# A change to a kernel

A Trainium2 kernel in raw Bass. Each change is traced through the code before it is run; then its result is given, and at the end why.

## The inputs

From the reference program:

~~~python
kernel_name = 'mk_flamingo_gated_d2_seqx_r4_ec4d10'
~~~

The reference program's inputs, by name, type and shape:

~~~text
x: float32 [4, 1024, 256]
ctx_1024: float32 [4, 77, 256]
mask_BxSxS2_bk0: bool [4, 1024, 77]
mask_1x1xSxS2_bk0: bool [1, 1, 1024, 77]
g_xattn: float32 [2]
g_ffn: float32 [2]
L0_xattn_Wq: float32 [256, 256]
L0_xattn_Wk: float32 [256, 256]
L0_xattn_Wv: float32 [256, 256]
L0_ffn_A: float32 [6, 100, 16]
L0_ffn_B: float32 [6, 16, 256]
L0_ffn_w_gate: float32 [256, 6]
L0_ffn_wt_w: float32 [256, 256]
L0_ffn_wt_b: float32 [256]
L0_ffn_wd_w: float32 [256, 256]
L0_ffn_wd_b: float32 [256]
L0_ffn_scale: float32 [1]
L1_xattn_Wv: float32 [16, 16]
L1_xattn_Wk: float32 [16, 16]
L1_xattn_Wq: float32 [16, 16]
L1_xattn_Wo: float32 [256, 256]
L1_xattn_bo: float32 [256]
L1_ffn_g_info: float32 [12, 2, 256]
L1_ffn_W_qkv: float32 [256, 768]
L1_ffn_W_proj: float32 [256, 256]
L1_ffn_b_proj: float32 [256]
~~~

## The kernel

This version passes the check below. Parts that the changes do not touch are left out, as marked.

~~~python
from contextlib import ExitStack
import numpy as np
import concourse.bass as bass
from concourse import mybir
F32 = mybir.dt.float32
BF16 = mybir.dt.bfloat16
U8 = mybir.dt.uint8
ALU = mybir.AluOpType
ACT = mybir.ActivationFunctionType
AX = mybir.AxisListType.X
B, S, C = 4, 1024, 256
KX = 77
H, D = 16, 16
E, L, R = 6, 100, 16
REG = 5
P = 128
T = B * S
NT = T // P
NC = T // 512
TB = S // P
# ... lines 21 to 27 left out
def build_program(nc, ins, out):
    ctx = ExitStack()
    with ctx:
# ... lines 31 to 34 left out
        X = sb("X", [P, NT, C])
# ... lines 36 to 39 left out
        XNT = R1[:, :].rearrange("p (j t) -> p j t", j=2)
        XN = sb("XN", [P, 2, 4, C])
        stats = sb("stats", [P, NT, 6])
        mv = sb("mv", [P, NT, 2])
        rstd = sb("rstd", [P, NT])
        mhalf = sb("mhalf", [P, NT])
        identF = sb("identF", [P, P])
# ... lines 47 to 49 left out
        ps = ctx.enter_context(nc.psum_tensor("ps", [P, 4096], F32))
        def bank(i, n=1):
            return ps[:, 512 * i:512 * (i + n)]
# ... lines 53 to 70 left out
        ballg, wtT, wdT = wa(0, 204, 2), wa(204, 512, 2), wa(716, 512, 2)
        ballT, wg = ballg[:, :, 0:96], ballg[:, :, 96:102]
        AT, A1x = wa(1228, 100), wa(1328, 98)
        BW = sb("BW", [P, C])
        BWt = sb("BWt", [P, 2, 97])
        wo1 = sb("wo1", [P, 2, C])
        wproj = sb("wproj", [P, 2, C])
        bo1 = sb("bo1", [P, C])
        bp2 = sb("bp2", [P, C])
# ... lines 80 to 90 left out
        s_ks = sem("setup_product")
        s_ksc = sem("setup_copied")
        s_st = sem("stats_done")
        s_ag = sem("aggregated")
# ... lines 95 to 97 left out
        s_xt = sem("chunk_transpose_copied")
# ... lines 99 to 115 left out
        s_e0 = sem("probs0")
# ... lines 117 to 119 left out
        s_x1 = sem("x1_added")
        NB16 = E * R
        OH96 = R3f[:, 0:1568].bitcast(BF16).rearrange("p (i n) -> p i n", i=NT)
        attn = R3f[:, 1568:4768].rearrange("p (i l) -> p i l", i=NT)
        OHT = R4[0:98, 0:2048].bitcast(BF16)
        ysel = R2f[0:NB16, 0:4096]
        yg = R2f[0:NB16 + E, 0:4096]
# ... lines 127 to 132 left out
        eq6 = small[:, 64:256].rearrange("p (i e) -> p i e", e=E)
# ... lines 134 to 139 left out
        s_wf = sem("ffn0_weights_loaded")
        s_fc = sem("ffn0_constants")
        s_xg = sem("gated_ln_added")
        s_gl = sem("gate_logits")
# ... lines 144 to 146 left out
        s_y = sem("y_product")
        s_yc = sem("y_copied")
# ... lines 149 to 165 left out
        XP = nc.dram_tensor("x_parts", (3, C, T), BF16).ap()
        KXP = nc.dram_tensor("ctx_key_parts", (3, C, B * KX), BF16).ap()
# ... lines 168 to 186 left out
        On = R1[:, :].rearrange("p (i c) -> p i c", i=NT)
# ... lines 188 to 239 left out
        QP = nc.dram_tensor("q_parts", (3, B * C, S), BF16).ap()
        KP = nc.dram_tensor("k_parts", (3, B * C, S), BF16).ap()
# ... lines 242 to 247 left out
        V2 = R3[:, :].rearrange("p (u k n) -> p u k n", u=UNITS, k=TB)
# ... lines 249 to 256 left out
        VST = [R5[:, 1024 * n:1024 * n + 1024].rearrange("p (k j d) -> p k j d", k=TB, j=4) for n in range(2)]
# ... lines 258 to 272 left out
        PnT = W[:, 1024:2048].rearrange("p (k n) -> p k n", k=TB)
# ... lines 274 to 404 left out
        USERS = [("score", n) for n in range(4 * SHIFT)]
# ... lines 406 to 424 left out
        def _(sp):
            def load_x(b):
                sp.dma_start(X[:, TB * b:TB * b + TB, :],
# ... lines 428 to 438 left out
            sp.dma_start(wg, ins["w_gate"].rearrange("(j p) n -> p j n", p=P)).then_inc(s_wf, 16)
            sp.dma_start(ballT, ins["ballT"].rearrange("(j p) n -> p j n", p=P)).then_inc(s_wf, 16)
            sp.dma_start(wtT, ins["wtT"].rearrange("(j p) n -> p j n", p=P)).then_inc(s_wf, 16)
            sp.dma_start(wdT, ins["wdT"].rearrange("(j p) n -> p j n", p=P)).then_inc(s_wf, 16)
            sp.dma_start(AT[0:NB16, :], ins["AT"]).then_inc(s_wf, 16)
            sp.wait_ge(s_fc, 2)
            sp.dma_start(A1x[1:L, 0:NB16], ins["A1"][1:L, :]).then_inc(s_wf, 16)
            sp.dma_start(BWt[:, :, 96], ins["wt_b"].rearrange("(j p) -> p j", p=P),
                         allow_slow_non_contiguous=True).then_inc(s_wf, 16)
            sp.dma_start(BW[97:98, :], ins["wd_b"].rearrange("(a n) -> a n", a=1)).then_inc(s_wf, 16)
            sp.dma_start(fscale, ins["scale"].rearrange("(a n) -> a n", a=1).to_broadcast([P, 1])).then_inc(s_wf, 16)
            sp.dma_start(wo1[:, :, :], ins["wo1T"].rearrange("(j p) n -> p j n", p=P)).then_inc(s_w1, 16)
            sp.dma_start(wproj[:, :, :], ins["wproj"].rearrange("(j p) n -> p j n", p=P)).then_inc(s_w1, 16)
            sp.dma_start(bo1[:, :], ins["bo1"].rearrange("(a n) -> a n", a=1).to_broadcast([P, C])).then_inc(s_w1, 16)
            sp.dma_start(bp2[:, :], ins["bproj"].rearrange("(a n) -> a n", a=1).to_broadcast([P, C])).then_inc(s_w1, 16)
# ... lines 454 to 499 left out
            def write_qk(dst, c, filled, written):
                rows = slice(C * (c // 2), C * (c // 2) + C)
# ... lines 502 to 555 left out
            for k in (2, 0, 1, 3):
                for b in range(B):
                    row = TB * (B * k + b)
                    sp.dma_start(CR[k, b].rearrange("g (i n) -> i g n", n=P),
                                 clsT[row:row + TB].unsqueeze(1).to_broadcast([TB, 4, P])
# ... lines 561 to 609 left out
            def store_out(c):
                sp.wait_ge(s_x3, NC + c + 1)
                sp.dma_start(out[c // 2].rearrange("(i p) c -> p i c", p=P)[:, 4 * (c % 2):4 * (c % 2) + 4, :],
                             X[:, 4 * c:4 * c + 4, :]).then_inc(s_out, 16)
# ... lines 614 to 649 left out
        def _(pool):
            pool.memset(identF[:, :], 0.0).then_inc(s_const, 1)
# ... lines 652 to 655 left out
            pool.affine_select(out=identF[:, :], in_=identF[:, :], compare_op=ALU.not_equal, fill=1.0,
                               base=0, pattern=[[-1, P]], channel_multiplier=1).then_inc(s_const, 1)
            pool.wait_ge(s_const, 5)
            pool.tensor_copy(identB[:, :], identF[:, :]).then_inc(s_const, 1)
# ... lines 660 to 664 left out
            def ln_rstd(k, batches=range(B)):
                for b in batches:
                    v = slice(TB * b, TB * b + TB)
                    pool.wait_ge(s_ag, B * k + b + 1)
                    pool.tensor_scalar(rstd[:, v], mv[:, v, 1], LN_EPS, None, ALU.add).then_inc(s_rs, 1)
# ... lines 670 to 675 left out
            for e in range(E):
                pool.memset(wtie[:, e:e + 1], float(E - e)).then_inc(s_fc, 1)
            ln_rstd(1)
            pool.wait_ge(s_fc, 2 + E)
            pool.wait_ge(s_wf, 16 * 9)
            pool.tensor_scalar(AT[0:NB16, :], AT[0:NB16, :], C ** -0.5, None, ALU.mult).then_inc(s_fc, 1)
            pool.memset(tiny, TINY).then_inc(s_v1m, 1)
            pool.wait_ge(s_y, NC)
            pool.wait_ge(s_ks, 9)
# ... lines 685 to 737 left out
            for m in range(2 * UNITS):
# ... lines 739 to 745 left out
                if m in (20, 23, 26, 29):
                    b = (m - 20) // 3
                    pool.wait_ge(s_xn, NC * 2 + 2 * b + 2)
                    xs = X[:, TB * b:TB * b + TB, :]
                    pool.tensor_tensor(xs, xs, bo1[:, :].unsqueeze(1).to_broadcast([P, TB, C]), ALU.add).then_inc(s_xb, 1)
# ... lines 751 to 761 left out
            for b in range(B):
                pool.memset(regm[0:REG, TB * b:TB * b + 1], 1.0).then_inc(s_c2, 1)
# ... lines 764 to 783 left out
            pool.wait_ge(s_vf, NC)
            def stage_values(u, j):
                pool.tensor_copy(VST[j][:, :, :, 0:D].unsqueeze(1),
                                 V2[:, bass.ds(u, 1)].rearrange("p u k (j d) -> p u k j d", j=4)).then_inc(s_vst, 1)
            for j in range(2):
                stage_values(j, j)
            pool.wait_ge(s_vst, 2)
            pool.wait_ge(s_qp, 3 * NC)
            for j in range(2):
                pool.memset(KST[j][NEG_ROW:MAX_ROW + 1], 1.0).then_inc(s_one, 1)
                pool.wait_ge(s_one, j + 1)
            pool.wait_ge(s_gb, 2)
            pool.wait_ge(s_xn, 4 * NC)
            for b in range(B):
                xs = X[:, TB * b:TB * b + TB, :]
                pool.tensor_tensor(xs, xs, bp2[:, :].unsqueeze(1).to_broadcast([P, TB, C]), ALU.add).then_inc(s_xb, 1)
            def divide_out(k, half):
                pool.wait_ge(s_od2[half], 80 * (2 * k + 2))
                pool.wait_ge(s_dd2[half], 48 * (k + 1))
                o = OT2[:, k % 2, k // 2, 512 * half:512 * half + 512]
                pool.tensor_tensor(o, o, Den2[half], ALU.mult).then_inc(s_nd2, 1)
            for u in range(UNITS):
                if u >= 3 and u % 2 == 1:
                    for half in range(2):
                        divide_out((u - 3) // 2, half)
                if u + 2 < UNITS:
                    pool.wait_ge(s_pv2, 2 + 16 * (u + 1))
                    stage_values(u + 2, u % 2)
            for half in range(2):
                divide_out(UNITS // 2 - 1, half)
        @block.scalar
        def _(act):
            for n, (dst, i, rows, cols) in enumerate(
                    [(kT0[:, j, :], 4 + j, P, 308) for j in range(2)]
                    + [(KW0[:, j, :], 6 + j, P, 308) for j in range(2)]):
                act.wait_ge(s_ks, n + 1)
                act.copy(dst, bank(i)[0:rows, 0:cols]).then_inc(s_ksc, 1)
# ... lines 821 to 828 stand in the diff
                    then(c)
            def probs0(b):
                act.wait_ge(s_nb0, 3 * b + 3)
                act.activation(P0[:, b, :], bank(4 + 2 * (b % 2), 2)[0:KX, :], ACT.Exp, bias=nb0[:, b:b + 1],
                               scale=1.0 / 16, accum_out=den0[:, b:b + 1]).then_inc(s_e0, 1)
            def beside_copies(c):
                if c == 1:
                    act.wait_ge(s_g, 32)
                    act.activation(gates[:, :], graw, ACT.Tanh).then_inc(s_gt, 1)
                    act.preload_act_table_set("natural_log_exp_and_others")
# ... lines 839 to 855 stand in the diff
            act.wait_ge(s_k1, 2)
            act.copy(kpart[:, 0], bank(2, 2).rearrange("p (j n) -> p j n", j=2)[:, :, 0:308]).then_inc(s_k1c, 1)
            for c in range(NC):
                act.wait_ge(s_ot, c + 1)
                act.copy(OHT[:, 512 * c:512 * c + 512], bank(4 + c % 2)[0:98, :]).then_inc(s_otc, 1)
            for c in range(NC):
                act.wait_ge(s_am, c + 1)
                for i in range(4):
                    ex = act.activation(attn[:, 4 * c + i, :], bank(4 + c % 2)[:, L * i:L * i + L], ACT.Exp,
                                        bias=amx[:, 4 * c + i, :])
                ex.then_inc(s_ae, 1)
            for c in range(NC):
                act.wait_ge(s_at, c + 1)
                act.copy(aT[:, 512 * c:512 * c + 512], bank(6 + c % 2)[0:L, :]).then_inc(s_atc, 1)
            act.wait_ge(s_atc, NC)
            def exponential(c):
                act.wait_ge(s_dl, c + 1)
                if c >= 3:
                    act.wait_ge(s_x2, c - 2)
                act.activation(comb[:, c % 3], bank(2 * (c % 2), 2), ACT.Exp, scale=fscale).then_inc(s_de, 1)
            def zero_factor(c):
                act.wait_ge(s_de, c + 1)
                if c >= 2:
                    act.wait_ge(s_z2, c - 1)
                act.activation(zfix[c % 2], comb[:, c % 3], ACT.Relu, bias=tiny, scale=-(2.0 ** 127)).then_inc(s_z1, 1)
            def log(c):
                act.wait_ge(s_z2, c + 1)
                act.activation(comb[:, c % 3], comb[:, c % 3], ACT.Ln).then_inc(s_ln, 1)
            def part_h(n, src):
                c = n // 2
                act.wait_ge(s_tr, NC * 2 + half_place(n) + 1)
                if c in (2, 3):
                    act.wait_ge(s_dl, NC)
                elif c >= 4:
                    act.wait_ge(s_pw[c % 2], 16 * (c // 2))
                act.copy(parts_of(c)[:, 0, n % 2], src).then_inc(s_ph, 1)
            def part_m(n):
                act.wait_ge(s_pr, half_place(n) + 1)
                act.copy(parts_of(n // 2)[:, 1, n % 2], xres[:, n // 2 % 2, n % 2]).then_inc(s_pm, 1)
# ... lines 895 to 912 left out
            for j in range(2):
                act.copy(V1a[:, :, 8 * j:8 * j + 8, 0:D],
# ... lines 915 to 920 left out
            def stage_rows1(m):
# ... lines 922 to 924 left out
                act.copy(mrow1[:, m % 2], bank(2)[SR:SR1, :]).then_inc(s_mrs, 1)
            def copy_out1(m):
# ... lines 927 to 929 left out
                act.copy(Oe[:, m % 2], bank(7)).then_inc(s_oc, 1)
# ... lines 931 to 949 left out
            for c in range(NC):
# ... lines 951 to 953 left out
                act.copy(OnT[:, c % 2], bank(2 * (c % 2), 2).rearrange("p (j t) -> p j t", j=2)).then_inc(s_onc, 1)
            def transpose_copy(c):
                act.wait_ge(s_tr, NC * 4 + c + 1)
                act.copy(XNT3[:, :, 512 * c:512 * c + 512],
                         bank(4, 2).rearrange("p (j t) -> p j t", j=2)).then_inc(s_xt, 1)
            def copy_sums(c):
# ... lines 960 to 962 left out
                act.copy(sums, bank(0)).then_inc(s_smc, 1)
            transpose_copy(0)
            for c in range(NC):
# ... lines 966 to 971 left out
                act.copy(PB2[:, c % 2, 0], q).then_inc(s_qh, 1)
# ... lines 973 to 979 left out
                act.copy(PB2[:, c % 2, 1], resQ[:, c % 2]).then_inc(s_qm, 1)
            for c in range(NC):
# ... lines 982 to 986 left out
                act.copy(PB2[:, c % 2, 0], k_pair(c).rearrange("p (j t) -> p j t", j=2)).then_inc(s_kh, 1)
# ... lines 988 to 990 left out
                act.copy(PB2[:, c % 2, 1], resK).then_inc(s_km, 1)
# ... lines 992 to 995 left out
            for b in range(B):
# ... lines 997 to 1004 left out
                act.copy(PnT, bank(6, 2).rearrange("p (k n) -> p k n", k=TB)).then_inc(s_rpc, 1)
# ... lines 1006 to 1015 left out
            def copy_out2(u, half):
# ... lines 1017 to 1019 left out
                act.copy(Oe2[:, half, :], bank(7)).then_inc(s_oe2, 1)
# ... lines 1021 to 1037 left out
        def _(pe):
# ... lines 1039 to 1043 left out
            for j in range(2):
                for i in range(2):
                    mm = pe.matmul(bank(4 + j)[:, 0:308], wk0[:, i, P * j:P * j + P], ctxT[:, i, :],
                                   start=(i == 0), stop=(i == 1))
                mm.then_inc(s_ks, 1)
            pe.wait_ge(s_ksc, 2)
            for j in range(2):
                for i in range(2):
                    mm = pe.matmul(bank(6 + j)[:, 0:308], wq0[:, i, P * j:P * j + P], kT0[:, i, :],
                                   start=(i == 0), stop=(i == 1))
                mm.then_inc(s_ks, 1)
            for n in range(2):
                for b in (2 * n, 2 * n + 1):
                    for i in range(2):
                        mm = pe.matmul(bank(4 + n)[0:KX, C * (b % 2):C * (b % 2) + C],
                                       ctxT[:, i, KX * b:KX * b + KX], wv0[:, i, :],
                                       start=(i == 0 and b % 2 == 0), stop=(i == 1), skip_group_check=True)
                mm.then_inc(s_ks, 1)
            def ln_transposes(k, then=lambda c: None, chunks=range(NC)):
                pe.wait_ge(s_const, 8)
                for c in chunks:
                    pe.wait_ge(s_xn, NC * k + c + 1)
                    if NC * k + c >= 2:
                        pe.wait_ge(s_xt, NC * k + c - 1)
                    for j in range(2):
                        for i in range(4):
                            mm = pe.transpose(bank(2 * (c % 2) + j)[:, P * i:P * i + P],
                                              ln_chunk_buf(c)[:, i, P * j:P * j + P], identF[:, :])
                    mm.then_inc(s_tr, 1)
                    then(c)
            def scores0(b):
                pe.wait_ge(s_xt, 2 * b + 2)
                if b < 2:
                    pe.wait_ge(s_ksc, 6)
                else:
                    pe.wait_ge(s_e0, b - 1)
                for q in range(2):
                    for i in range(2):
                        mm = pe.matmul(bank(4 + 2 * (b % 2) + q)[0:KX, :], KW0[:, i, KX * b:KX * b + KX],
# ... lines 1083 to 1088 stand in the diff
                    pe.wait_ge(s_xt, 6)
                if b == 1:
                    scores0(2)
                    pe.wait_ge(s_x1, 4)
                    ln_transposes(0, chunks=range(6, NC))
# ... lines 1094 to 1143 stand in the diff
            pe.wait_ge(s_bd, 3)
            pe.wait_ge(s_xt, 2 * NC)
            for j in range(2):
                mm = pe.matmul(bank(j)[:, 0:308], bd[:, 1, :], ctxT[:, j, :], start=True, stop=True)
            mm.then_inc(s_k1, 1)
            pe.wait_ge(s_k1c, 1)
            for j in range(2):
                mm = pe.matmul(bank(2 + j)[:, 0:308], bd[:, 2, :], k1T[:, j, :], start=True, stop=True)
            mm.then_inc(s_k1, 1)
            pe.wait_ge(s_gc, 7)
            for c in range(NC):
                if c >= 2:
                    pe.wait_ge(s_otc, c - 1)
                for i in range(4):
                    mm = pe.matmul(bank(4 + c % 2)[0:98, P * i:P * i + P], OH96[:, 4 * c + i, :], identB[:, :],
                                   start=True, stop=True)
                mm.then_inc(s_ot, 1)
            pe.wait_ge(s_otc, NC)
            def token_products(c, i, first):
                t = 512 * c + P * i
                o = bank(2 * (c % 2) + i // 2)[:, C * (i % 2):C * (i % 2) + C]
                if first:
                    for j in range(2):
                        pe.matmul(o, XNT[:, j, t:t + P], wdT[:, j, :], start=(i % 2 == 0 and j == 0), stop=False,
                                  skip_group_check=True)
                    return
                mm = pe.matmul(o, usel[:, t:t + P], BW[0:98, :], start=(c >= 2 and i % 2 == 0), stop=(c < 2),
                               skip_group_check=True)
                if c >= 2:
                    for j in range(2):
                        mm = pe.matmul(o, XNT[:, j, t:t + P], wdT[:, j, :], start=False, stop=(j == 1),
                                       skip_group_check=True)
                return mm
            pe.wait_ge(s_fc, 3 + E)
            for c in range(NC):
                pe.wait_ge(s_ys, c + 1)
                if c >= 2:
                    pe.wait_ge(s_ae, c - 1)
                for i in range(4):
                    t = 512 * c + P * i
                    mm = pe.matmul(bank(4 + c % 2)[:, L * i:L * i + L], ysel[:, t:t + P], AT[0:NB16, :],
                                   start=(i == 0), stop=True, skip_group_check=True)
# ... lines 1186 to 1189 left out
            for c in range(NC):
# ... lines 1191 to 1193 left out
                for i in range(4):
                    mm = pe.transpose(bank(6 + c % 2)[0:L, P * i:P * i + P], attn[:, 4 * c + i, :], identF[:, :])
# ... lines 1196 to 1204 left out
            def transpose_half(n, dst):
                pe.wait_ge(s_xn, NC * 2 + n // 2 + 1)
                for i in range(4):
                    mm = pe.transpose(dst[:, P * i:P * i + P],
                                      ln_chunk_buf(n // 2)[:, i, P * (n % 2):P * (n % 2) + P], identF[:, :])
# ... lines 1210 to 1223 left out
            for j in range(2):
                for b in range(B):
                    mm = pe.matmul(bank(j)[0:KX, P * b:P * b + P], ctxT[:, j, KX * b:KX * b + KX], bd[:, 0, :],
                                   start=(b == 0), stop=True, skip_group_check=True)
# ... lines 1228 to 1240 left out
            def max_product1(u, qs):
                b, hg = u // 4, u % 4
                pe.wait_ge(s_xs[u % 3], 16 * STACK_DMAS * (u // 3 + 1))
                for q in qs:
# ... lines 1245 to 1248 left out
                    pe.matmul(o, mb1[:, P * q:P * q + P], I4, start=True, stop=False, skip_group_check=True)
                    for j in range(4):
                        mm = pe.matmul(o[:, KX * j:KX * j + KX], Xs[u % 3][0:SR, j, P * q:P * q + P],
                                       K1s[0:SR, 4 * hg + j, KX * b:KX * b + KX], start=False, stop=True,
                                       skip_group_check=True)
# ... lines 1254 to 1290 left out
            def out_transposes1(m):
# ... lines 1292 to 1294 left out
                for i in range(4):
                    mm = pe.transpose(bank(3)[:, P * i:P * i + P], Oe[:, m % 2, P * i:P * i + P], identF[:, :])
# ... lines 1297 to 1313 left out
            def transposes1(c):
                if c >= 2:
                    pe.wait_ge(s_onc, c - 1)
                for j in range(2):
                    for i in range(4):
                        mm = pe.transpose(bank(2 * (c % 2) + j)[:, P * i:P * i + P],
                                          On[:, 4 * c + i, P * j:P * j + P], identF[:, :])
# ... lines 1321 to 1325 left out
            for c in range(NC):
# ... lines 1327 to 1333 left out
                for i in range(4):
                    o = bank(4 + 2 * (c % 2) + i // 2)[:, C * (i % 2):C * (i % 2) + C]
                    for j in range(2):
                        mm = pe.matmul(o, OnT[:, c % 2, j, P * i:P * i + P], wo1[:, j, :],
                                       start=(i % 2 == 0 and j == 0), stop=(j == 1), skip_group_check=True)
                mm.then_inc(s_wo, 1)
            def transposes3(c):
# ... lines 1341 to 1343 left out
                else:
                    pe.wait_ge(s_xt, NC * 2 + c)
                for j in range(2):
                    for i in range(4):
                        mm = pe.transpose(bank(4 + j)[:, P * i:P * i + P],
                                          ln_chunk_buf(c)[:, i, P * j:P * j + P], identF[:, :])
# ... lines 1350 to 1361 left out
            def sim_transposes(c):
# ... lines 1363 to 1365 left out
                for i in range(4):
                    mm = pe.transpose(bank(1)[:, P * i:P * i + P], sums[:, P * i:P * i + P], identF[:, :])
                mm.then_inc(s_smt, 1)
            def projection(o, kind, c):
                for j in range(2):
                    for i in range(2):
                        mm = pe.matmul(o[:, 512 * j:512 * j + 512],
                                       wqkv[:, i, C * kind + P * j:C * kind + P * j + P],
                                       XNT3[:, i, 512 * c:512 * c + 512], start=(i == 0), stop=(i == 1))
                mm.then_inc(s_qp, 1)
            def value_projection(c):
                for i in range(4):
                    for j in range(2):
                        mm = pe.matmul(bank(6 + i // 2)[:, C * (i % 2):C * (i % 2) + C],
                                       XNT3[:, j, 512 * c + P * i:512 * c + P * i + P], wqkv[:, j, 2 * C:3 * C],
                                       start=(i % 2 == 0 and j == 0), stop=(j == 1), skip_group_check=True)
# ... lines 1382 to 1393 left out
            def register_transposes(b):
# ... lines 1395 to 1399 left out
                for k in range(TB):
                    mm = pe.transpose(bank(6 + k // 4)[:, P * (k % 4):P * (k % 4) + P], Pn[:, P * k:P * k + P],
                                      identF[:, :])
                mm.then_inc(s_rpt, 1)
            def register_values(b):
                pe.wait_ge(s_rpc, b + 1)
                for k in range(TB):
                    for j in range(2):
                        mm = pe.matmul(bank(6)[64 * j:64 * j + 64, 0:P], PnT[:, k, 64 * j:64 * j + 64],
                                       V2[:, 4 * b + 2 * j:4 * b + 2 * j + 2, k, :],
                                       start=(k == 0), stop=(k == TB - 1))
# ... lines 1411 to 1420 left out
            for c in range(NC):
                if c + 1 < NC:
                    transposes3(c + 1)
                pe.wait_ge(s_xt, NC * 2 + c + 1)
# ... lines 1425 to 1433 left out
            for c in range(NC):
                if c >= 2:
                    pe.wait_ge(s_krs, c - 1)
                else:
                    pe.wait_ge(s_xt, NC * 3)
# ... lines 1439 to 1454 left out
                if c == 3:
                    pe.wait_ge(s_sc2, 9)
                    pe.transpose(bank(0)[0:2, 0:P], mm2, identF[:, :]).then_inc(s_cp, 1)
# ... lines 1458 to 1460 left out
                if c == 5:
                    pe.wait_ge(s_sc2, CLS_DONE - 1)
                    pe.transpose(bank(0)[:, 0:P], cls.rearrange("p k i -> p (k i)"), identF[:, :]).then_inc(s_cp, 1)
# ... lines 1464 to 1468 left out
            def take_third(what, n):
                place = PLACE[what, n]
                if place >= 3:
                    before, i = USERS[place - 3]
                    pe.wait_ge(s_sfree if before == "score" else s_bfree, i + 1)
# ... lines 1474 to 1482 left out
            def max_rows(o, half):
                pe.transpose(o[0:16, 0:P], MX[:, half].rearrange("p j q -> p (j q)"), identF[:, :]).then_inc(s_turn, 1)
            def values2(u, s, j):
# ... lines 1486 to 1489 left out
                for h in range(4):
                    mm = pe.matmul(bank(7)[32 * h:32 * h + 32, :], VST[j][:, k, h, :], PR[:, s % 2, h, :],
                                   start=(k == 0), stop=(k == TB - 1))
# ... lines 1493 to 1540 left out
            def project2(i):
# ... lines 1542 to 1552 left out
                o = bank(2 * (c % 2) + q // 2)[:, C * (q % 2):C * (q % 2) + C]
                for j in range(2):
                    mm = pe.matmul(o, OT2[:, j, c // 2, 512 * (c % 2) + P * q:512 * (c % 2) + P * q + P],
                                   wproj[:, j, :], start=(q % 2 == 0 and j == 0), stop=(j == 1),
                                   skip_group_check=True)
                if q == 3:
                    mm.then_inc(s_wo, 1)
            pe.sem_inc(s_pv2, 2)
            n = 0
            for what, arg in PROLOGUE:
                if what == "register scores":
                    register_scores(arg)
                elif what == "register transposes":
                    register_transposes(arg)
                elif what == "register values":
                    register_values(arg)
                elif what == "register sum":
                    register_sum(arg)
                else:
                    if n == 0:
                        pe.wait_ge(s_krs, NC)
                        pe.wait_ge(s_mst[0], 16 * MSTACK_DMAS)
                    if what == "tile":
                        max_tile(n, arg, 0)
                    else:
                        o = take_pair(n)
                        pe.wait_ge(s_tfree, 16)
                        max_rows(o, arg)
                    n += 1
            pe.wait_ge(s_one, 2)
            pe.wait_ge(s_stk[0], 16 * STACK2_DMAS)
            pe.wait_ge(s_row[0], 16)
            pe.wait_ge(s_rgn, B)
            for i in range(4 * SHIFT):
                scores2(0, i // 4, i % 4, 0)
                if i < LEAD:
                    max_tile(n + i, 32 - LEAD + i, 0)
            pe.wait_ge(s_vst, 1)
            for s in range(SHIFT - 1):
                values2(0, s, 0)
            for u in range(UNITS):
                body_pe(u, u % 2, (u + 1) // 2 + 1, last=u + 1 == UNITS)
            for i in range(14, NT):
# ... lines 1596 to 1612 stand in the diff
                    if NC * k + c >= 2:
                        before = (0, NC, 2 * NC, 4 * NC)[k]
                        halves = 4 if c in (2, 3) else 2 * (c - 1)
                        dve.wait_ge(s_tr, before + (halves if k == 2 and c >= 2 else c - 1))
                    if k == 1 and c >= 2:
                        dve.wait_ge(s_xg, c - 1)
                    for i in range(4):
                        ins_ = dve.tensor_scalar(ln_chunk_buf(c)[:, i, :], X[:, 4 * c + i, :],
                                                 mv[:, 4 * c + i, 0:1], rstd[:, 4 * c + i:4 * c + i + 1],
                                                 ALU.subtract, ALU.mult)
                    ins_.then_inc(s_xn, 1)
                    then(c)
            def stats0(b):
                dve.wait_ge(s_x[b], 16)
                for i in range(TB * b, TB * b + TB):
                    dve.bn_stats(stats[:, i, :], X[:, i, :]).then_inc(s_st, 1)
                for i in range(TB * b, TB * b + TB):
                    dve.wait_ge(s_st, i + 1)
                    ins_ = dve.bn_aggr(mv[:, i, :], stats[:, i, :])
                ins_.then_inc(s_ag, 1)
            def maximum0(b):
                sc = bank(4 + 2 * (b % 2), 2)[0:KX, :]
                dve.wait_ge(s_s0, b + 1)
                dve.copy_predicated(sc, M0[:, b, :], masked.to_broadcast([KX, S])).then_inc(s_nb0, 1)
                dve.wait_ge(s_nb0, 3 * b + 1)
                dve.tensor_reduce(mx0[:, b:b + 1], sc, AX, ALU.max).then_inc(s_nb0, 1)
                dve.wait_ge(s_nb0, 3 * b + 2)
                dve.tensor_scalar(nb0[:, b:b + 1], mx0[:, b:b + 1], -1.0 / 16, None, ALU.mult).then_inc(s_nb0, 1)
            def scale_values0(b):
                dve.wait_ge(s_e0, b + 1)
                dve.reciprocal(rd0[:, b:b + 1], den0[:, b:b + 1]).then_inc(s_rd0, 1)
                dve.wait_ge(s_rd0, b + 1)
                dve.tensor_scalar(V0s[:, b, :], V0[:, b, :], rd0[:, b:b + 1], gates[0:KX, 0:1],
                                  ALU.mult, ALU.mult).then_inc(s_v0, 1)
            stats0(0)
            stats0(1)
            ln_chunks(0, range(2), lambda c: None)
            stats0(2)
            stats0(3)
            ln_chunks(0, range(2, 4), lambda c: None)
            dve.wait_ge(s_const, 8)
            dve.wait_ge(s_m0, 64)
            dve.wait_ge(s_gt, 1)
            maximum0(0)
            ln_chunks(0, range(4, 6), lambda c: None)
# ... lines 1658 to 1681 stand in the diff
                                  w16[:, i, :].unsqueeze(1).to_broadcast([P, 8, 16]),
                                  blk[:, :].unsqueeze(2).to_broadcast([P, 8, 16]), ALU.mult).then_inc(s_bd, 1)
            G = bank(7)[:, 0:E * NT].rearrange("p (i e) -> p i e", e=E)
            dve.wait_ge(s_fc, 2 + E)
            dve.wait_ge(s_gl, NC)
            dve.tensor_reduce(gmx, G, AX, ALU.max).then_inc(s_gc, 1)
            dve.wait_ge(s_gc, 1)
            dve.tensor_tensor(eq6, G, gmx.unsqueeze(2).to_broadcast([P, NT, E]), ALU.is_equal).then_inc(s_gc, 1)
            dve.wait_ge(s_gc, 2)
            dve.tensor_tensor(eq6, eq6, wtie.unsqueeze(1).to_broadcast([P, NT, E]), ALU.mult).then_inc(s_gc, 1)
            dve.wait_ge(s_gc, 3)
            dve.tensor_reduce(gm2, eq6, AX, ALU.max).then_inc(s_gc, 1)
            dve.wait_ge(s_gc, 4)
            dve.tensor_tensor(eq6, eq6, gm2.unsqueeze(2).to_broadcast([P, NT, E]), ALU.is_equal).then_inc(s_gc, 1)
            dve.wait_ge(s_gc, 5)
            dve.tensor_copy(OH96[:, :, 0:NB16].rearrange("p i (e r) -> p i e r", e=E),
                            eq6.unsqueeze(3).to_broadcast([P, NT, E, R])).then_inc(s_gc, 1)
            dve.memset(OH96[:, :, NB16:98], 1.0).then_inc(s_gc, 1)
            for c in range(NC):
                dve.wait_ge(s_otc, c + 1)
                v = slice(512 * c, 512 * c + 512)
                dve.tensor_tensor(ysel[:, v], ysel[:, v], OHT[0:NB16, v], ALU.mult).then_inc(s_ys, 1)
            dve.wait_ge(s_k1c, 2)
            dve.tensor_tensor(kr1, bank(2, 2).rearrange("p (j n) -> p j n", j=2)[:, :, 0:308], kpart[:, 0],
                              ALU.subtract).then_inc(s_kr, 1)
            dve.wait_ge(s_kr, 1)
            dve.tensor_copy(kpart[:, 1], kr1).then_inc(s_kr, 1)
            dve.wait_ge(s_kr, 2)
            dve.tensor_tensor(kr1, kr1, kpart[:, 1], ALU.subtract).then_inc(s_kr, 1)
            dve.wait_ge(s_kr, 3)
            dve.tensor_copy(kpart[:, 2], kr1).then_inc(s_kr, 2)
            def attn_sum(c):
                v = slice(4 * c, 4 * c + 4)
                dve.wait_ge(s_ae, c + 1)
                dve.tensor_reduce(asum[:, v, :], attn[:, v, :], AX, ALU.add).then_inc(s_as, 1)
                dve.wait_ge(s_as, c + 1)
                dve.reciprocal(arec[:, v, :], asum[:, v, :]).then_inc(s_ar, 1)
# ... lines 1719 to 1733 left out
            def add_log(c):
                xs = X[:, 4 * c:4 * c + 4, :].rearrange("p i n -> p (i n)")
                dve.wait_ge(s_ln, c + 1)
                dve.scalar_tensor_tensor(xs, comb[:, c % 3], gates[:, 2:3], xs, ALU.mult, ALU.add).then_inc(s_x2, 1)
            def stats2(b):
                dve.wait_ge(s_x2, 2 * b + 2)
                for i in range(TB * b, TB * b + TB):
                    dve.bn_stats(stats[:, i, :], X[:, i, :]).then_inc(s_st, 1)
                for i in range(TB * b, TB * b + TB):
                    dve.wait_ge(s_st, NT * 2 + i + 1)
                    ins_ = dve.bn_aggr(mv[:, i, :], stats[:, i, :])
                ins_.then_inc(s_ag, 1)
# ... lines 1746 to 1760 left out
            ln_chunks(2, [0, 1], lambda c: None)
# ... lines 1762 to 1771 left out
            ln_chunks(2, [2], lambda c: None)
            add_zero_factor(7)
            add_log(6)
            ln_chunks(2, [3], lambda c: None)
# ... lines 1776 to 1790 left out
            def normalise1(m):
# ... lines 1792 to 1799 left out
                dst = On[:, TB * b + 4 * q:TB * b + 4 * q + 4, 64 * hg:64 * hg + 64]
# ... lines 1801 to 1807 left out
            for m in range(2 * UNITS):
# ... lines 1809 to 1811 left out
                if m in CHUNKS:
                    ln_chunks(2, [CHUNKS[m]], lambda c: None)
# ... lines 1814 to 1829 left out
            def x3_batch(b):
                for c in (2 * b, 2 * b + 1):
                    dve.wait_ge(s_wo, c + 1)
                    dve.wait_ge(s_xb, b + 1)
                    xs = X[:, 4 * c:4 * c + 4, :]
# ... lines 1835 to 1837 left out
            def stats3(tiles):
                for i in tiles:
                    dve.bn_stats(stats[:, i, :], X[:, i, :]).then_inc(s_st, 1)
            def aggregate3(b):
                for i in range(TB * b, TB * b + TB):
                    dve.wait_ge(s_st, NT * 3 + i + 1)
                    ins_ = dve.bn_aggr(mv[:, i, :], stats[:, i, :])
                ins_.then_inc(s_ag, 1)
            for b in range(B):
                x3_batch(b)
                if b + 1 < B:
                    stats3(range(TB * b, TB * b + TB))
# ... lines 1850 to 1856 left out
                if b == 2:
                    ln_chunks(3, range(2), lambda c: None)
# ... lines 1859 to 1864 left out
            for c in range(NC):
                if c + 2 < NC:
                    ln_chunks(3, [c + 2], lambda c: None)
# ... lines 1868 to 1877 left out
                if c < 2:
                    stats3(range(NT - TB + 4 * c, NT - TB + 4 * c + 4))
# ... lines 1880 to 1884 left out
            def link(ins_, wait=True):
                ch[0] += 1
                ins_.then_inc(s_sc2, 1)
                if wait:
                    dve.wait_ge(s_sc2, ch[0])
            def class_chain(c):
# ... lines 1891 to 1906 left out
                if c == 3:
                    dve.wait_ge(s_cp, 1)
                    link(dve.tensor_reduce(mmr, bank(0)[0:2, 0:P], AX, ALU.max))
                    link(dve.tensor_scalar(mmd, identF[0:2, 0:2], mmr, None, ALU.mult))
# ... lines 1911 to 2026 left out
            def x4_chunk(c):
                dve.wait_ge(s_wo, NC + c + 1)
                dve.wait_ge(s_xb, B + c // 2 + 1)
                xs = X[:, 4 * c:4 * c + 4, :]
# ... lines 2031 to 2048 left out
def kernel(**inputs):
# ... lines 2050 to 2054 left out
    lay = {
        "x": i["x"],
        "ctxT": i["ctx_1024"].transpose(2, 0, 1).reshape(C, B * KX),
# ... lines 2058 to 2065 left out
        "ballT": i["L0_ffn_B"].transpose(2, 0, 1).reshape(C, E * R),
        "AT": i["L0_ffn_A"].transpose(0, 2, 1).reshape(E * R, L),
        "A1": i["L0_ffn_A"].transpose(1, 0, 2).reshape(L, E * R),
        "wtT": i["L0_ffn_wt_w"].T,
        "wt_b": i["L0_ffn_wt_b"],
        "wdT": i["L0_ffn_wd_w"].T,
# ... lines 2072 to 2089 left out
    out = nc.dram_tensor("out_0", (B, S, C), F32, kind="ExternalOutput").ap()
# ... lines 2091 to 2093 left out
~~~

## The check

Each version is built for the chip and then run in the instruction-level simulator with its race detector on. The run must end, and the outputs must be finite and agree with the reference within bounds. A version can fail by a data race, a semaphore race, a deadlock, NaN or inf, wrong values, a read of memory that it has not written, or a refusal by the build. The simulator fills memory that was never written with NaN and refuses most reads of bytes that still belong to an earlier tile.

## Change 1, to the kernel above

~~~diff
--- before.py
+++ after.py
@@ -821,8 +821,8 @@
             for n in range(2):
                 act.wait_ge(s_ks, 5 + n)
                 act.copy(V0[:, 2 * n:2 * n + 2, :], bank(4 + n)[0:KX, :].rearrange("p (b n) -> p b n", b=2)).then_inc(s_ksc, 1)
-            def ln_copy(k, then=lambda c: None):
-                for c in range(NC):
+            def ln_copy(k, then=lambda c: None, chunks=range(NC)):
+                for c in chunks:
                     act.wait_ge(s_tr, NC * k + c + 1)
                     act.copy(XNT[:, :, 512 * c:512 * c + 512],
                              bank(2 * (c % 2), 2).rearrange("p (j t) -> p j t", j=2)).then_inc(s_xt, 1)
@@ -839,17 +839,19 @@
                 if c in (3, 5):
                     probs0((c - 3) // 2)
             ln_copy(0, beside_copies)
-            for b in range(2, B):
-                probs0(b)
-            for j in range(2):
-                act.wait_ge(s_ks, 6 + j + 1)
-                act.copy(BWt[:, j, 0:NB16], bank(4 + j)[:, 0:NB16]).then_inc(s_ksc, 1)
-            act.wait_ge(s_ks, 6 + 3)
-            act.copy(BW[0:97, :], bank(6)[0:97, 0:C]).then_inc(s_ksc, 1)
             def y_copy(c):
                 act.wait_ge(s_y, c + 1)
                 act.copy(yg[:, 512 * c:512 * c + 512], bank(5 + c % 2)[0:NB16 + E, :]).then_inc(s_yc, 1)
-            ln_copy(1, lambda c: y_copy(c - 1) if c >= 1 else None)
+            probs0(2)
+            ln_copy(1, chunks=range(2))
+            probs0(3)
+            y_copy(0)
+            act.wait_ge(s_ks, 6 + 2)
+            act.copy(BWt[:, :, 0:NB16], bank(4)[:, 0:2 * NB16].rearrange("p (j n) -> p j n", j=2)).then_inc(s_ksc, 2)
+            act.wait_ge(s_ks, 6 + 3)
+            act.copy(BW[0:97, :], bank(4)[0:97, C:2 * C]).then_inc(s_ksc, 1)
+            y_copy(1)
+            ln_copy(1, lambda c: y_copy(c - 1) if c >= 3 else None, range(2, NC))
             y_copy(NC - 1)
             act.wait_ge(s_k1, 1)
             act.copy(k1T, bank(0, 2).rearrange("p (j n) -> p j n", j=2)[:, :, 0:308]).then_inc(s_k1c, 1)
@@ -1083,6 +1085,34 @@
                                        XNT[:, i, S * b + 512 * q:S * b + 512 * q + 512],
                                        start=(i == 0), stop=(i == 1))
                 mm.then_inc(s_s0, 1)
+            def y_and_gates(c):
+                pe.wait_ge(s_xt, NC + c + 1)
+                if c >= 2:
+                    pe.wait_ge(s_yc, c - 1)
+                else:
+                    pe.wait_ge(s_wf, 16 * 9)
+                    pe.wait_ge(s_e0, 3 + c)
+                for j in range(2):
+                    mm = pe.matmul(bank(5 + c % 2)[0:NB16 + E, :], ballg[:, j, :], XNT[:, j, 512 * c:512 * c + 512],
+                                   start=(j == 0), stop=(j == 1))
+                mm.then_inc(s_y, 1)
+            def gates_back(c):
+                pe.wait_ge(s_yc, c + 1)
+                for i in range(4 * c, 4 * c + 4):
+                    mm = pe.matmul(bank(7)[:, E * i:E * i + E], yg[:, P * i:P * i + P],
+                                   identF[0:NB16 + E, NB16:NB16 + E], start=(i == 0), stop=True,
+                                   skip_group_check=True)
+                mm.then_inc(s_gl, 1)
+            def expert_products():
+                for j in range(2):
+                    for i in range(2):
+                        mm = pe.matmul(bank(4)[:, NB16 * j:NB16 * j + NB16], wtT[:, i, P * j:P * j + P], ballT[:, i, :],
+                                       start=(j == 0 and i == 0), stop=(i == 1), skip_group_check=True)
+                    mm.then_inc(s_ks, 1)
+                pe.wait_ge(s_ksc, 8)
+                for j in range(2):
+                    mm = pe.matmul(bank(4)[0:97, C:2 * C], BWt[:, j, :], wdT[:, j, :], start=(j == 0), stop=(j == 1))
+                mm.then_inc(s_ks, 1)
             ln_transposes(0, lambda c: scores0(c // 2) if c in (1, 3) else None, range(6))
             for b in range(B):
                 if b == 0:
@@ -1094,50 +1124,34 @@
                     pe.wait_ge(s_xt, NC)
                 if b == 2:
                     scores0(3)
+                    ln_transposes(1, chunks=range(2))
+                if b == 3:
+                    y_and_gates(0)
+                    expert_products()
                 pe.wait_ge(s_v0, b + 1)
                 for g in range(4):
                     n = 4 * b + g
                     if n >= 4:
                         pe.wait_ge(s_x1, n - 3)
+                    if b == 2:
+                        pe.wait_ge(s_xt, NC + 1 + g // 2)
                     for i in range(2):
                         q = P * (2 * g + i)
                         mm = pe.matmul(bank(g)[:, C * i:C * i + C], P0[:, b, q:q + P], V0s[:, b, :],
                                        start=(i == 0), stop=True, skip_group_check=True)
                     mm.then_inc(s_o0, 1)
-            pe.wait_ge(s_wf, 16 * 9)
-            pe.wait_ge(s_e0, B)
-            for j in range(2):
-                for i in range(2):
-                    mm = pe.matmul(bank(4 + j)[:, 0:NB16], wtT[:, i, P * j:P * j + P], ballT[:, i, :],
-                                   start=(i == 0), stop=(i == 1))
-                mm.then_inc(s_ks, 1)
-            pe.wait_ge(s_ksc, 8)
-            for j in range(2):
-                mm = pe.matmul(bank(6)[0:97, 0:C], BWt[:, j, :], wdT[:, j, :], start=(j == 0), stop=(j == 1))
-            mm.then_inc(s_ks, 1)
-            pe.wait_ge(s_x1, 4 * B)
-            pe.wait_ge(s_ksc, 9)
-            def y_and_gates(c):
-                pe.wait_ge(s_xt, NC + c + 1)
-                if c >= 2:
-                    pe.wait_ge(s_yc, c - 1)
-                for j in range(2):
-                    mm = pe.matmul(bank(5 + c % 2)[0:NB16 + E, :], ballg[:, j, :], XNT[:, j, 512 * c:512 * c + 512],
-                                   start=(j == 0), stop=(j == 1))
-                mm.then_inc(s_y, 1)
-            def gates_back(c):
-                pe.wait_ge(s_yc, c + 1)
-                for i in range(4 * c, 4 * c + 4):
-                    mm = pe.matmul(bank(7)[:, E * i:E * i + E], yg[:, P * i:P * i + P],
-                                   identF[0:NB16 + E, NB16:NB16 + E], start=(i == 0), stop=True,
-                                   skip_group_check=True)
-                mm.then_inc(s_gl, 1)
             def with_y(c):
                 if c >= 1:
                     y_and_gates(c - 1)
                 if c >= 2:
                     gates_back(c - 2)
-            ln_transposes(1, with_y)
+            y_and_gates(1)
+            pe.wait_ge(s_e0, B)
+            gates_back(0)
+            pe.wait_ge(s_x1, 4 * B - 2)
+            ln_transposes(1, chunks=[2])
+            pe.wait_ge(s_x1, 4 * B)
+            ln_transposes(1, with_y, range(3, NC))
             y_and_gates(NC - 1)
             gates_back(NC - 2)
             gates_back(NC - 1)
@@ -1596,17 +1610,6 @@
                 project2(i)
         @block.vector
         def _(dve):
-            def ln_stats(k, before):
-                for b in range(B):
-                    before(b)
-                    for i in range(TB * b, TB * b + TB):
-                        dve.bn_stats(stats[:, i, :], X[:, i, :]).then_inc(s_st, 1)
-                    for i in range(TB * b, TB * b + TB):
-                        dve.wait_ge(s_st, NT * k + i + 1)
-                        ins_ = dve.bn_aggr(mv[:, i, :], stats[:, i, :])
-                    ins_.then_inc(s_ag, 1)
-                    if k >= 1 and b == 2:
-                        ln_chunks(k, range(2), lambda c: None)
             def ln_chunks(k, chunks, then):
                 for c in chunks:
                     dve.wait_ge(s_rs, 2 * (B * k + c // 2) + 2)
@@ -1658,24 +1661,48 @@
             maximum0(1)
             scale_values0(0)
             ln_chunks(0, range(6, NC), lambda c: None)
-            def xattn0_batch(b):
-                if 1 <= b < B - 1:
-                    maximum0(b + 1)
+            def add_values0(b):
                 for g in range(4):
                     dve.wait_ge(s_o0, 4 * b + g + 1)
                     xs = X[:, TB * b + 2 * g:TB * b + 2 * g + 2, :]
                     dve.tensor_tensor(xs, bank(g).rearrange("p (i c) -> p i c", i=2), xs, ALU.add).then_inc(s_x1, 1)
-                if b + 1 < B:
-                    scale_values0(b + 1)
                 dve.wait_ge(s_x1, 4 * b + 4)
+            def stats1(b):
+                for i in range(TB * b, TB * b + TB):
+                    dve.bn_stats(stats[:, i, :], X[:, i, :]).then_inc(s_st, 1)
+                for i in range(TB * b, TB * b + TB):
+                    dve.wait_ge(s_st, NT + i + 1)
+                    ins_ = dve.bn_aggr(mv[:, i, :], stats[:, i, :])
+                ins_.then_inc(s_ag, 1)
             def gated_ln(c):
                 dve.wait_ge(s_xn, NC + c + 1)
                 xs = X[:, 4 * c:4 * c + 4, :]
                 dve.scalar_tensor_tensor(xs, ln_chunk_buf(c), gates[:, 2:3], xs, ALU.mult, ALU.add).then_inc(s_xg, 1)
-            ln_stats(1, xattn0_batch)
-            for c in range(2):
-                gated_ln(c)
-            ln_chunks(1, range(2, NC), gated_ln)
+            add_values0(0)
+            scale_values0(1)
+            stats1(0)
+            maximum0(2)
+            add_values0(1)
+            scale_values0(2)
+            ln_chunks(1, range(2), lambda c: None)
+            maximum0(3)
+            stats1(1)
+            add_values0(2)
+            scale_values0(3)
+            stats1(2)
+            gated_ln(0)
+            ln_chunks(1, [2], lambda c: None)
+            add_values0(3)
+            gated_ln(1)
+            ln_chunks(1, [3], lambda c: None)
+            gated_ln(2)
+            ln_chunks(1, [4], lambda c: None)
+            stats1(3)
+            for c in range(5, NC):
+                gated_ln(c - 2)
+                ln_chunks(1, [c], lambda c: None)
+            gated_ln(NC - 2)
+            gated_ln(NC - 1)
             dve.wait_ge(s_w1, 16 * 28)
             for i in range(3):
                 dve.tensor_tensor(bd[:, i, :].rearrange("p (g d) -> p g d", g=8),
~~~

### Trace

1. Hunks in order.
 - ACT `ln_copy` gains `chunks`.
 - ACT order: `probs0(2)`, first two k=1 copies, `probs0(3)`, `y_copy(0)`, one `BWt` copy from bank 4 (`s_ksc` +2), `BW` copy from bank 4, `y_copy(1)`, then the rest.
 - PE: `y_and_gates`, `gates_back` and `expert_products` move up; the products now use only bank 4.
 - PE, b=2: transposes of chunks 0 and 1 in banks 0-3. PE, b=3: y(0) and the expert products. Products of b=2 gain `s_xt` waits.
 - PE tail: y(1), gates_back(0), chunk 2 after `s_x1` 14, then chunks 3-7. The waits `s_x1` 16, `s_ksc` 9 and `s_wf` move or go.
 - DVE: `ln_stats` and `xattn0_batch` are removed; an unrolled order of adds, stats, LN chunks and `gated_ln` replaces them.

2. Can transposes for chunks 0 and 1 overwrite unread products of b=1 in banks 0-3? Chunk 0 waits `s_xn` 9 and `s_xt` 7. `s_xn` 9 comes from `ln_chunks(1, range(2))`, which DVE issues after `add_values0(1)`, and that ends in `dve.wait_ge(s_x1, 8)`. All four banks have been read by then. In the other direction, b=2 products wait `s_xt` 9 for g=0,1 (banks 0,1) and 10 for g=2,3 (banks 2,3), the exact ACT copies of chunks 0 and 1. Closed both ways.

3. Products of b=3 do not wait on `s_xt`. For n=12..15 they wait `s_x1` 9..12, and increment 9+g is the read of bank g for b=2. Chunk 2 goes to banks 0,1 after `s_x1` 14, the reads of g=0,1 for b=3. Chunk 3 goes to banks 2,3 after 16. Chunk 4 waits `s_xt` 11, the copy of chunk 2; chunk 7 waits 14, that of chunk 5. Each is exact.

4. Banks 4-7. `scores0(2)` holds 4,5 and `scores0(3)` holds 6,7. `y_and_gates(0)` writes bank 5 after `s_e0` 3 (`probs0(2)` finished). `expert_products` follows it on PE, so bank 4 is free too. `y_and_gates(1)` writes bank 6 after `s_e0` 4. `gates_back(0)` writes bank 7 after `s_e0` 4. `y_and_gates(2)` reuses bank 5 after `s_yc` 1; c=7 reuses bank 6 after `s_yc` 6. No pair is left open.

5. Two groups share bank 4. Does the second lose its start? Only j=0,i=0 has `start`, clearing the bank's bits. j=0,i=1 adds in columns 0:96. j=1,i=0 lands in 96:192, where bits are clear, and overwrites; j=1,i=1 adds. This is the disjoint-column idiom of the Trainium skill's PSUM page. The next product, columns 256:512, starts with `start`, clearing bits but not data, and only after `pe.wait_ge(s_ksc, 8)`. The copy view, 192 columns as `(j n)` with n=96, matches `BWt[:, :, 0:NB16]`. PE and ACT never overlap on bank 4: ACT waits `s_ks` 8, PE waits `s_ksc` 8, then ACT waits 9.

6. Counts. `s_ksc`: four key copies, two value copies make 6, +2 gives 8, +1 gives 9. `s_ks`: 6, 7, 8, 9. `s_wf` has nine DMAs by listing (wg, ballT, wtT, wdT, AT, A1x, BWt column, BW row, fscale), so 16 * 9 fits; `BWt[:, :, 96]` is loaded before the product that reads 97 columns. The wait now stands ahead of the b=3 products. SP waits `s_fc` 2; what raises it first and lines 428 to 438 are left out, so no cycle can be shown there.

7. The wait `s_ksc` 9 is gone. Who orders the read of bank 4 and the write of `BW`? PE next writes bank 4 for `s_ot`, after `s_k1c` 1, an ACT copy issued later than the `BW` copy. The skill's PSUM page calls the ScalarE queue strict FIFO, and the same kind of cover holds for the four `attn` activations whose last alone increments. `token_products` reads `BW` later still. Covered.

8. Deadlock by hand, DVE. add(0) needs `s_o0` 4. scale(1) needs `s_e0` 2. stats1(0) gives `s_ag` 5. maximum0(2) needs `s_s0` 3, which PE gives after b=0 products. add(1) needs `s_o0` 8; PE first passes `s_x1` 4, transposes chunks 6 and 7 (already normalised) and waits `s_xt` 8. scale(2) needs `s_e0` 3: ACT runs `probs0(2)` straight after `ln_copy(0)`. `ln_chunks(1)` c=0,1 needs `s_rs` 10 and `s_tr` 7, 8: available. maximum0(3) needs `s_s0` 4; PE issues `scores0(3)` before its k=1 transposes. add(2) needs `s_o0` 12, with `s_xt` 9 and 10 from ACT: nothing there waits on DVE beyond the issued chunks. scale(3) needs `s_e0` 4 from `probs0(3)`, whose `s_nb0` 12 is in.

9. Continue. LN chunk 2 needs `s_rs` 12, `s_tr` 9 and `s_xg` 1; gated_ln(0) precedes. PE at b=3 runs y(0), then the expert products, waiting `s_ksc` 8. ACT reaches that copy after `probs0(3)` and `y_copy(0)` (`s_y` 1, already issued). add(3) then proceeds. Chunk 3: `s_tr` 10, `s_xg` 2. Chunk 4: `s_rs` 14, `s_tr` 11, `s_xg` 3; PE reaches transpose 2 through y(1), `s_yc` 1 and `s_x1` 14. Chunk 7: `s_rs` 16, `s_tr` 14, `s_xg` 6, from gated_ln(5). ACT at c=3 copies, then `y_copy(2)` needs `s_y` 3; PE gives it in `with_y(3)` before gates_back(1), which needs `s_yc` 2. Last trip: y_copy(6) in c=7, y_copy(7) after. No cycle.

10. Values. Are statistics taken before the gated add touches X? stats1(0) and LN chunks 0,1 precede gated_ln(0),(1). stats1(1) precedes gated_ln(2). stats1(2) precedes gated_ln(4), and stats1(3) precedes gated_ln(6). `s_st` thresholds NT+i+1 are met in batch order 0,1,2,3, as are `s_ag` 5..8. XN holds two chunks: chunk c overwrites c-2 after `s_xg` c-1 and its transpose. Right.

11. Overlays. XNT columns 0:1024 are rewritten after `s_tr` 9, behind `scores0(0)` on PE. `y_copy(0)` and `y_copy(1)` write `yg` columns 0:1024 in R2f; the first now runs before the b=3 products read `P0` and `V0s`, whose homes are left out. If `P0` lay there batch-major, those columns would be batch 0, already consumed. Printed lines show no conflict.

12. Forecast: banks, counts and cycles close. The riskiest new access is the k=1 transpose into banks 0-3 between two batches of products; `s_xn` behind `dve.wait_ge(s_x1, 4 * b + 4)` and the new `s_xt` waits close it. The residual risk is the early `yg` write and the early `s_wf` wait. A pass is expected.

Verdict before the run: it passes the check (chance of passing: 85 in 100).

### Result

The version passed the check. It also gave the right result on a Trainium2 chip.

## Why change 1 passed

A near version failed with a data race:

~~~text
PsumBankConflict: PSUM bank conflict (core 0): Activation READ(ps) and the earlier PE WRITE(ps) both use PSUM bank 4, partitions 0-31, and nothing orders them: the earlier instruction is PE instruction #142 and engine Activation is only synchronized with PE instructions through #140.
Prior Instruction I-5448 :  PE Matmult out=[dt.float32@ps_set+2144:[[4096, 128], [1, 96]]] in=[dt.float32@W_set+2254:[[4608, 128], [1, 96]], dt.float32@W_set+2740:[[4608, 128], [1, 128]]] start_tensor_calc=False stop_tensor_calc=True tile_size=(128, 128) tile_position=(0, 0)  update:S[setup_product]++1
[cut]
~~~

From that version to this one:

~~~diff
--- before.py
+++ after.py
@@ -847,7 +847,6 @@
             probs0(3)
             y_copy(0)
-            for j in range(2):
-                act.wait_ge(s_ks, 6 + j + 1)
-                act.copy(BWt[:, j, 0:NB16], bank(4)[:, NB16 * j:NB16 * j + NB16]).then_inc(s_ksc, 1)
+            act.wait_ge(s_ks, 6 + 2)
+            act.copy(BWt[:, :, 0:NB16], bank(4)[:, 0:2 * NB16].rearrange("p (j n) -> p j n", j=2)).then_inc(s_ksc, 2)
             act.wait_ge(s_ks, 6 + 3)
             act.copy(BW[0:97, :], bank(4)[0:97, C:2 * C]).then_inc(s_ksc, 1)
~~~

The easiest place to break is PSUM bank 4, where both halves of the `wtT`/`ballT` product now sit side by side. PE raises `s_ks` to 7 after j=0 and to 8 after j=1, and both halves write bank 4, partitions 0-127. The line that keeps it right is `act.wait_ge(s_ks, 6 + 2)`: ACT reads the bank only after the j=1 matmuls have finished, then copies 192 columns at once and adds 2, so `pe.wait_ge(s_ksc, 8)` still holds PE back from the third product.

The near version waited `6 + j + 1`, so its first copy, after `s_ks` 7, could read columns 0:96 while PE wrote columns 96:192. The message fits: the earlier write is a PE matmul with 96 output columns at `ps_set+2144`, which is 2048 + 96, with `start_tensor_calc=False stop_tensor_calc=True`: the last matmul of j=1. ACT was synchronised only through #140, and #142 is two later. Disjoint columns do not help, since the message and the Trainium skill's PSUM page both go by bank and partitions. The older code was safe because j=0 and j=1 used banks 4 and 5.

The trace in hindsight. The forecast was right. Step 5 decided it: it gives the waits 8, 8 and 9 on bank 4 and concludes that PE and ACT never overlap there. It does not say that a wait for 7 would collide, and step 12 names the transposes into banks 0-3 as riskiest; the near version shows bank 4 was at least as exposed. Step 6 rests on left-out lines for what raises `s_fc`, and step 11 for the homes of `P0` and `V0s`; the batch-major layout of `P0` is a guess. The pass settles both for the simulator: no deadlock from the earlier `s_wf` wait, no race on the early `yg` write. The chip run gave the right result.

When products that had separate PSUM banks are packed into one bank on the same 32-partition quadrants, check that each reader on another engine waits for the last matmul into that bank and those quadrants that is not itself held back until the read is done, not for the increment of its own columns.
